# A change to a kernel

A Trainium2 kernel in raw Bass. Each change is traced through the code before it is run; then its result is given, and at the end why.

## The inputs

The reference program's inputs, by name, type and shape:

~~~text
x: float32 [4, 256, 256]
ctx_1024: float32 [4, 256, 128]
L0_xattn_in_proj_w: float32 [256, 128]
L0_xattn_conv_w: float32 [256, 4]
L0_xattn_conv_b: float32 [256]
L0_xattn_x_proj_w: float32 [40, 256]
L0_xattn_dt_proj_w: float32 [256, 8]
L0_xattn_dt_proj_b: float32 [256]
L0_xattn_A_log: float32 [256, 16]
L0_xattn_D: float32 [256]
L0_ffn_w_gate: float32 [1024, 256]
L0_ffn_w_up: float32 [1024, 256]
L0_ffn_w_down: float32 [256, 1024]
L1_xattn_in_proj_w: float32 [256, 128]
L1_xattn_conv_w: float32 [256, 1, 4]
L1_xattn_conv_b: float32 [256]
L1_xattn_x_proj_w: float32 [40, 256]
L1_xattn_dt_proj_w: float32 [256, 8]
L1_xattn_dt_proj_b: float32 [256]
L1_xattn_A_log: float32 [256, 16]
L1_xattn_D: float32 [256]
L1_ffn_gate_w: float32 [256, 8]
L1_ffn_w1: float32 [8, 256, 176]
L1_ffn_w3: float32 [8, 256, 176]
L1_ffn_w2: float32 [8, 176, 256]
~~~

## The kernel

This version passes the check below. Parts that the changes do not touch are left out, as marked.

~~~python
import numpy as np
import concourse.bass as bass
from concourse import mybir
from contextlib import ExitStack
P = 128
B, L, DX = 4, 256, 256
TOK = B * L
TT = L // P
DM, DI, DS, DR, DC = 128, 256, 16, 8, 4
HV = DI // P
NG, NM = 4, 4
GC = P // NG
W = NM * L
NPASS = 2 * B
BP = HV * NG
NBLK = NPASS * BP
NR = 8
KX = DX // P
HID = 1024
NE, EI = 8, 176
MOE = NE * EI
EPS = 1e-5
NPART = 3
PADW = DC - 1 + L
BIG = 1.0e18
ACT_FLOOR = -1e-15
UNITS = [(0, 0, 1), (0, 1, 1), (0, 2, 2), (1, 0, 2), (1, 2, 2)]
def pass_of(i):
    lay, b0, _ = UNITS[i]
    return lay * B + b0
def unit_of(p):
    return max(i for i in range(len(UNITS)) if pass_of(i) <= p)
def tiles_of(p):
    return HID // P if p < B else MOE // P
def groups_of(p):
    return (tiles_of(p) + 1) // 2
def group(p, j):
    return range(2 * j, min(2 * j + 2, tiles_of(p)))
def first_group(p):
    return sum(groups_of(i) for i in range(p))
HIDDEN_ON_POOL = ({1, 3}, {1, 3}, {1, 3}, {1, 3}, set(), set(), set(), set())
WEIGH_ON_POOL = {4, 5, 6}
def hidden_on_pool(p, j):
    return j in HIDDEN_ON_POOL[p]
def weigh_on_pool(p):
    return p in WEIGH_ON_POOL
CONV = ((-20, -20), (0, 1), (4, 6), (8, 10), (12, 14))
CONV_SILU = (-19, 2, 7, 11, 15)
PREP = dict(project_x=0, keep_x=1, project_dt=2, dt_abs=3, dt_exp=4, dt_ln=4, dt_more=4, lost=5, log=6, delta=7,
            delta_u=8)
PREP_AT = (-18, 3, 18, 50, 82)
GATE = dict(gate_stats=1, gate_aggr=2, gate_shift=2, gate_silu=5)
AFTER = dict(turn_y=3, add_y=4, ffn_stats=4, ffn_aggr=5, ffn_shift=5, ffn_norm=6, turn_x=7, keep_xt=7)
NET = 8
ROUTE = dict(route=9, top2=10, route_exp=11, route_w=12, turn_w=13, keep_w=14)
WEIGHT = 14
def schedule():
    at = {}
    def put(slot, *step):
        at.setdefault(slot, []).append(step)
    for i in range(len(UNITS)):
        for h in range(HV):
            put(CONV[i][h], "conv", i, h)
            put(CONV_SILU[i], "conv_silu", i, h)
        for name, off in PREP.items():
            put(PREP_AT[i] + off, name, i)
    for q in range(NPASS // 2):
        for name, off in GATE.items():
            put(32 * q + off, name, q)
    for p in range(NPASS):
        e = 16 * (p + 1)
        for name, off in AFTER.items():
            put(e + off, name, p)
        n, moe = groups_of(p), p >= B
        k = e + NET
        for j in range(n):
            put(k, "gate", p, j)
            put(k + 1, "tanh", p, j)
            put(k + 1, "silu", p, j)
            put(k + 1, "up", p, j)
            if hidden_on_pool(p, j):
                put(k + 2, "keep_up", p, j)
            put(k + 2, "hidden", p, j)
            if moe:
                r = max(e + WEIGHT + j, k + 2)
                put(r, "weight", p, j)
                if weigh_on_pool(p):
                    put(r + 1, "keep_weight", p, j)
                put(r + 1, "weigh", p, j)
            if (p, j) == (B - 1, n - 1):
                put(k + 1, "fetch", 0)
                put(k + 2, "fetch", 1)
            k += 2
        if moe:
            for name, off in ROUTE.items():
                put(e + off, name, p)
            k += 1
        for t in range(TT):
            put(k, "down", p, t)
            k += 2
        put(k, "add_down", p)
        if p == B - 1:
            put(k, "fetch", 2)
    return at
AT = schedule()
SLOTS = range(min(AT), max(AT) + 1)
READER = {"conv": "conv_silu", "project_x": "keep_x", "project_dt": "dt_more", "turn_y": "add_y", "turn_x": "keep_xt",
          "route": "top2", "turn_w": "keep_w", "gate": "silu", "up": "hidden", "weight": "weigh", "down": "add_down"}
def bank_uses():
    slot_of = {step: slot for slot, steps in AT.items() for step in steps}
    uses, ready, count = {}, [min(AT)] * 3, [0] * 7
    for slot in SLOTS:
        if slot == 2 * NBLK + 1:
            ready += [2 * NBLK - 1] * 4
        for kind, p, *at in AT.get(slot, []):
            if kind not in READER or (kind == "down" and at[0]):
                continue
            pair = kind == "project_dt"
            for i in range(2) if pair else at[:1] if kind != "down" else (None,):
                use = (kind, p) if i is None else (kind, p, i)
                reader = ("keep_weight" if kind == "weight" and weigh_on_pool(p) else
                          "keep_up" if kind == "up" and hidden_on_pool(p, at[0]) else READER[kind])
                b = ready.index(min(ready))
                uses[use] = (b, count[b])
                count[b] += 1
                ready[b] = slot_of[(reader, p) if pair or i is None else (reader,) + use[1:]]
            if not pair and kind != "down" and not at:
                use = (kind, p)
                b = ready.index(min(ready))
# ... lines 130 to 133 left out
USE = bank_uses()
def build(nc, x, ctx_t, in_proj_t, conv_w, channel, x_proj_t, dt_proj_t, a_log, w_gate_t, w_up_t, w_down_t,
          route_w, w1_t, w3_t, w2_t, sel_sum, ident, sel_weight, small, bc_rows, out):
    f32, bf16, u32 = mybir.dt.float32, mybir.dt.bfloat16, mybir.dt.uint32
    ALU, ACT = mybir.AluOpType, mybir.ActivationFunctionType
    ctx = ExitStack()
    with ctx:
        def sb(name, shape, dt=f32):
            return ctx.enter_context(nc.sbuf_tensor(name, shape, dt))
        def sem(name):
            return ctx.enter_context(nc.semaphore(name))
        xs = sb("xs", [P, TOK // P, DX])
        ctxt = sb("ctxt", [P, B, PADW])
        chan = sb("chan", [P, 2, HV, 3])
        xpr = sb("xpr", [P, 2, HV, DR + 2 * DS])
        dtp = sb("dtp", [DR, 2, HV, P])
# ... lines 150 to 166 left out
        xdbl = sb("xdbl", [DR + 2 * DS, 2 * L])
        mag = sb("mag", [P, HV, 2 * L])
        pos = sb("pos", [P, HV, 2 * L])
        val = sb("val", [P, 2, HV, 2 * L])
        spread = sb("spread", [P, HV, NG, 2, L])
        ring = sb("ring", [P, NR, NM, L])
# ... lines 173 to 201 left out
        hp = [ctx.enter_context(nc.psum_tensor(f"hp{i}", [P, NM, L], f32)) for i in range(2)]
        yps = ctx.enter_context(nc.psum_tensor("yps", [P, HV, L], f32))
        gen = [ctx.enter_context(nc.psum_tensor(f"gen{i}", [P, 2 * L], f32))[:] for i in range(3)]
# ... lines 205 to 207 left out
        in_taps1, in_ctx0, in_ctx1 = sem("in_taps1"), sem("in_ctx0"), sem("in_ctx1")
        in_w = [sem(f"in_{n}") for n in ("w1", "w3", "w2")]
        zeroed, wconv_made, a_exp, a_made, diag_made, selw_made = (sem(n) for n in (
            "zeroed", "wconv_made", "a_exp", "a_made", "diag_made", "selw_made"))
        bank_full = [sem(f"bank_full{i}") for i in range(7)]
        bank_read = [sem(f"bank_read{i}") for i in range(7)]
        mag_ready, exp_ready, ln_ready, more_ready = (sem(n) for n in (
            "mag_ready", "exp_ready", "ln_ready", "more_ready"))
        lost_ready, log_ready, delta_ready, du_ready = (sem(n) for n in (
            "lost_ready", "log_ready", "delta_ready", "du_ready"))
        bc_stored = sem("bc_stored")
        rep_in = [sem(f"rep_in{i}") for i in range(2)]
        spread_in = [[sem(f"spread_in{h}{g}") for g in range(NG)] for h in range(HV)]
        decayed, weighted, scanned, c_weighted, y_summed, y_gated = (sem(n) for n in (
            "decayed", "weighted", "scanned", "c_weighted", "y_summed", "y_gated"))
        half_set = sem("half_set")
        stats_made, aggregated, var_ready, rstd_ready, shift_ready = (
            [sem(f"{n}_{norm}") for norm in ("gate", "ffn")]
            for n in ("stats_made", "aggregated", "var_ready", "rstd_ready", "shift_ready"))
        gate_ready, ffn_normed, tanh_ready = (sem(n) for n in ("gate_ready", "ffn_normed", "tanh_ready"))
        routed, route_expd, weights_made = (sem(n) for n in ("routed", "route_expd", "weights_made"))
        weighed, pool_hidden, stored, dve_step = (sem(n) for n in ("weighed", "pool_hidden", "stored", "dve_step"))
        block = ctx.enter_context(nc.Block())
        def full(eng, use):
            b, n = USE[use]
            eng.wait_ge(bank_full[b], n + 1)
            return gen[b]
        def free(ins, use):
            ins.then_inc(bank_read[USE[use][0]], 1)
        def wait_read(eng, use):
            b, n = USE[use]
            eng.wait_ge(bank_read[b], n + 1)
        def block_of(k):
            p, r = divmod(k, BP)
            return (p, *divmod(r, NG))
        def group_use(n):
            p = max(i for i in range(NPASS) if first_group(i) <= n)
            return p, n - first_group(p)
        def pool_groups(p, j):
            before = sum(len(HIDDEN_ON_POOL[i]) for i in range(p))
            return before + sum(j is None or i <= j for i in HIDDEN_ON_POOL[p])
        def pool_weighed(p, j):
            return sum(groups_of(i) for i in sorted(WEIGH_ON_POOL) if i < p) + j + 1
        def wait_hidden(eng, p, j):
            if hidden_on_pool(p, j):
                eng.wait_ge(pool_hidden, pool_groups(p, j))
            else:
                wait_read(eng, ("up", p, j))
        def wait_final(eng, p, j):
            if p < B:
                wait_hidden(eng, p, j)
            elif weigh_on_pool(p):
                eng.wait_ge(weighed, pool_weighed(p, j))
            else:
                wait_read(eng, ("weight", p, j))
        def cols(i):
            _, b0, nb = UNITS[i]
            return slice(L * (b0 % 2), L * (b0 % 2) + L * nb)
        def ucols(i):
            _, b0, nb = UNITS[i]
            return slice(L * b0, L * (b0 + nb))
        def hidden_cols(p, j):
            return hid[:, p % 2, group(p, j)[0]:group(p, j)[-1] + 1, :]
        def wide(tile, p, j):
            return tile[:, 0:len(group(p, j)), :]
        def narrow(ps, p, j):
            return ps[:, 0:L * len(group(p, j))].rearrange("p (a n) -> p a n", n=L)
        def val_chain(eng, alu, i, stage):
            c, halves = cols(i), slice(0, HV)
            if stage == "lost":
                eng.wait_ge(more_ready, 2 * i + 1)
                if i == 0:
                    alu.scalar_tensor_tensor(out=val[:, 1, halves, c], in0=val[:, 1, halves, c], scalar=-1.0,
                                             in1=mag[:, halves, c], op0=ALU.add, op1=ALU.subtract)\
                        .then_inc(lost_ready, 1)
                else:
                    alu.tensor_tensor(val[:, 1, halves, c], val[:, 1, halves, c], mag[:, halves, c], ALU.add)\
                        .then_inc(lost_ready, 1)
            elif stage == "log":
                eng.wait_ge(ln_ready, i + 1)
                eng.wait_ge(lost_ready, i + 1)
                alu.tensor_tensor(val[:, 0, halves, c], val[:, 0, halves, c], val[:, 1, halves, c],
                                  ALU.add if i else ALU.subtract).then_inc(log_ready, 1)
            elif stage == "delta":
                eng.wait_ge(log_ready, i + 1)
                for h in range(HV):
                    wait_read(eng, ("project_dt", i, h))
                alu.tensor_tensor(val[:, 0, halves, c], val[:, 0, halves, c], pos[:, halves, c], ALU.add)\
                    .then_inc(delta_ready, 1)
            else:
                eng.wait_ge(delta_ready, i + 1)
                alu.tensor_tensor(val[:, 1, halves, c], val[:, 0, halves, c], u[:, UNITS[i][0], halves, ucols(i)],
                                  ALU.mult).then_inc(du_ready, 1)
                eng.wait_ge(du_ready, 2 * i + 1)
                nb = UNITS[i][2]
                alu.memset(val[:, 0, halves, c].rearrange("p h (b l) -> p h b l", b=nb)[:, :, :, 0:1], BIG)\
                    .then_inc(du_ready, 1)
        @block.sync
        def _(sync):
            sync.dma_start(taps[:, 0:HV], conv_w[0:1, 0:HV].to_broadcast([P, HV, DC, P])).then_inc(in_taps, 16)
            sync.dma_start(inp, in_proj_t).then_inc(in_proj, 16)
            sync.dma_start(ctxt[:, 0, DC - 1:], ctx_t[:, 0:L]).then_inc(in_ctx0, 16)
            sync.dma_start(xpr[:], x_proj_t).then_inc(in_par, 16)
            sync.dma_start(chan[:], channel).then_inc(in_par, 16)
            sync.dma_start(dtp[:], dt_proj_t).then_inc(in_par, 16)
            sync.dma_start(aneg[:], a_log).then_inc(in_par, 16)
            sync.dma_start(ctxt[:, 1:, DC - 1:], ctx_t[:, L:].rearrange("p (b l) -> p b l", b=B - 1))\
                .then_inc(in_ctx1, 16)
            sync.dma_start(taps[:, HV:], conv_w[0:1, HV:].to_broadcast([P, HV, DC, P])).then_inc(in_taps1, 16)
            sync.dma_start(idn[:], ident).then_inc(in_sel, 16)
            sync.dma_start(sely[:], sel_sum).then_inc(in_sel, 16)
            sync.dma_start(xs[:], x).then_inc(in_x, 16)
            sync.dma_start(selw32, sel_weight).then_inc(in_moe, 16)
            sync.dma_start(sml[:], small).then_inc(in_moe, 16)
            sync.dma_start(rw[:], route_w).then_inc(in_moe, 16)
            def store_bc(i):
                wait_read(sync, ("project_x", i))
                lay, _, nb = UNITS[i]
                sync.dma_start(bc_rows[lay, :, ucols(i)], xdbl[DR:, 0:L * nb]).then_inc(bc_stored, 16)
            def load_rep(p):
                lay, b = divmod(p, B)
                sync.wait_ge(bc_stored, 16 * (unit_of(p) + 1))
                if p >= 2:
                    sync.wait_ge(weighted, BP * (p - 1))
                    sync.wait_ge(c_weighted, BP * (p - 1))
                for i in range(NM):
                    src = bc_rows[lay, :, L * b:L * (b + 1)].rearrange("(q m i) l -> i q m l", q=2, i=NM)[i:i + 1]
                    sync.dma_start(bcrep[GC * i:GC * (i + 1), p % 2], src.to_broadcast([GC, 2, NM, L]))\
                        .then_inc(rep_in[p % 2], 16)
            def fill(p, h, g):
                b = p % B
                if p >= 1:
                    k = BP * (p - 1) + NG * h + g
                    sync.wait_ge(decayed, k + 1)
                    sync.wait_ge(weighted, k + 1)
                for i in range(NM):
                    sync.dma_start(spread[GC * i:GC * (i + 1), h, g],
                                   val[GC * g:GC * (g + 1), :, h, L * (b % 2):L * (b % 2 + 1)])\
                        .then_inc(spread_in[h][g], 16)
            for p in range(NPASS):
                if pass_of(unit_of(p)) == p:
                    store_bc(unit_of(p))
                load_rep(p)
                sync.wait_ge(du_ready, 2 * (unit_of(p) + 1))
                for h in range(HV):
                    for g in range(NG):
                        fill(p, h, g)
                if p == 0:
                    sync.dma_start(wg, w_gate_t).then_inc(in_ffn, 16)
                    sync.dma_start(wu, w_up_t).then_inc(in_ffn, 16)
                    sync.dma_start(wc[:, 0:HID // P, :], w_down_t).then_inc(in_ffn, 16)
            for p in range(B, NPASS):
                wait_read(sync, ("down", p))
# ... lines 361 to 364 left out
        def _(pe):
            def claim(use):
                b, n = USE[use]
                if n >= 1:
                    pe.wait_ge(bank_read[b], n)
                elif b >= 3:
                    pe.wait_ge(c_weighted, NBLK)
                return gen[b]
            def done(ins, use):
                ins.then_inc(bank_full[USE[use][0]], 1)
            def conv(i, h):
                lay, b0, nb = UNITS[i]
                pe.wait_ge(zeroed, 1)
                pe.wait_ge(in_ctx0, 16)
                if i >= 1:
                    pe.wait_ge(in_ctx1, 16)
                pe.wait_ge(wconv_made, lay * HV + h + 1)
                ps = claim(("conv", i, h))
                for k in range(DC):
                    last = nc.tensor.matmul(ps[:, 0:L * nb], wconv[:, lay * HV + h, k, :],
                                            ctxt[:, b0:b0 + nb, k:k + L], start=(k == 0), stop=(k == DC - 1))
                done(last, ("conv", i, h))
            def project_x(i):
                lay, _, nb = UNITS[i]
                for h in range(HV):
                    wait_read(pe, ("conv", i, h))
                pe.wait_ge(in_par, 64)
                ps = claim(("project_x", i))
                for h in range(HV):
                    last = nc.tensor.matmul(ps[0:DR + 2 * DS, 0:L * nb], xpr[:, lay, h, :], u[:, lay, h, ucols(i)],
                                            start=(h == 0), stop=(h == HV - 1))
                done(last, ("project_x", i))
            def project_dt(i):
                lay, _, nb = UNITS[i]
                wait_read(pe, ("project_x", i))
                for h in range(HV):
                    ps = claim(("project_dt", i, h))
                    done(nc.tensor.matmul(ps[:, 0:L * nb], dtp[:, lay, h, :], xdbl[0:DR, 0:L * nb],
                                          start=True, stop=True), ("project_dt", i, h))
            def sum_half(p, h):
                lay, b = divmod(p, B)
                n = 2 * p + h
                if n == 0:
                    pe.wait_ge(diag_made, 1)
                if n >= 1:
                    pe.wait_ge(y_gated, n)
                nc.tensor.matmul(yps[:, h, :], ddiag[:, lay * HV + h, :], u[:, lay, h, L * b:L * (b + 1)],
                                 start=True, stop=False, skip_group_check=True)
                pe.wait_ge(c_weighted, NG * (n + 1))
# ... lines 414 to 418 left out
            def turn_y(p):
                pe.wait_ge(y_gated, HV * (p + 1))
                ps = claim(("turn_y", p))
                for t in range(TT):
                    for h in range(HV):
                        last = nc.tensor.transpose(ps[:, t * DX + h * P:t * DX + (h + 1) * P],
                                                   sz[:, p % 2, h, t * P:(t + 1) * P], idn[:])
                done(last, ("turn_y", p))
            def turn_x(p):
                pe.wait_ge(ffn_normed, TT * (p + 1))
                ps = claim(("turn_x", p))
                for k in range(KX):
                    for t in range(TT):
                        last = nc.tensor.transpose(ps[:, k * L + t * P:k * L + (t + 1) * P],
                                                   xn[:, p % 2, t, k * P:(k + 1) * P], idn[:])
                done(last, ("turn_x", p))
            def route(p):
                wait_read(pe, ("turn_x", p))
                pe.wait_ge(in_moe, 48)
                ps = claim(("route", p))
                for t in range(TT):
                    for k in range(KX):
                        last = nc.tensor.matmul(ps[:, t * NE:(t + 1) * NE], xnt[:, p % 2, k, t * P:(t + 1) * P],
                                                rw[:, k, :], start=(k == 0), stop=(k == KX - 1))
                done(last, ("route", p))
            def turn_w(p):
                pe.wait_ge(weights_made, p - B + 1)
                ps = claim(("turn_w", p))
                for t in range(TT):
                    last = nc.tensor.transpose(ps[0:NPART * NE, t * P:(t + 1) * P],
                                               wprt[:, t].rearrange("p k e -> p (k e)"), idn[:])
                done(last, ("turn_w", p))
            def gate_or_up(p, j, which):
                if which == "gate" and j == 0:
                    wait_read(pe, ("turn_x", p))
                    if p == 0:
                        pe.wait_ge(in_ffn, 48)
                if p == B and j == 0:
                    pe.wait_ge(in_w[which == "up"], 16)
                w = ((wg, wu) if p < B else (w1, w3))[which == "up"]
                ps = claim((which, p, j))
                for a, t in enumerate(group(p, j)):
# ... lines 461 to 464 left out
            def weight(p, j):
                if j == 0:
                    pe.wait_ge(selw_made, 1)
                    wait_read(pe, ("turn_w", p))
                ps = claim(("weight", p, j))
                for a, t in enumerate(group(p, j)):
                    last = nc.tensor.matmul(ps[:, a * L:(a + 1) * L], selw[:, t * P:(t + 1) * P], wts[:],
                                            start=True, stop=True)
                done(last, ("weight", p, j))
            def down(p, t):
                if t == 0 and p == B:
                    pe.wait_ge(in_w[2], 16)
                ps = gen[USE[("down", p)][0]] if t else claim(("down", p))
                for j in range(groups_of(p)):
                    if t == 0:
                        wait_final(pe, p, j)
                    for k in group(p, j):
                        last = nc.tensor.matmul(ps[:, t * DX:(t + 1) * DX], hid[:, p % 2, k, t * P:(t + 1) * P],
                                                wc[:, k, :], start=(k == 0), stop=(k == tiles_of(p) - 1))
                if t == TT - 1:
                    done(last, ("down", p))
            for slot in SLOTS:
                n, r = divmod(slot - 9, 8)
                if r == 0 and 0 <= n < 2 * NPASS:
                    sum_half(*divmod(n, HV))
                for kind, p, *at in AT.get(slot, []):
                    if kind == "conv":
                        conv(p, *at)
                    elif kind == "project_x":
                        project_x(p)
                    elif kind == "project_dt":
                        project_dt(p)
                    elif kind == "turn_y":
                        turn_y(p)
                    elif kind == "turn_x":
                        turn_x(p)
                    elif kind == "route":
                        route(p)
                    elif kind == "turn_w":
                        turn_w(p)
                    elif kind == "gate" or kind == "up":
                        gate_or_up(p, at[0], kind)
                    elif kind == "weight":
                        weight(p, at[0])
                    elif kind == "down":
                        down(p, *at)
        @block.scalar
        def _(act):
            def conv_silu(i, h):
                ps = full(act, ("conv", i, h))
                lay, _, nb = UNITS[i]
                if i == 0 and h == 0:
                    act.wait_ge(in_par, 64)
                free(nc.scalar.activation(u[:, lay, h, ucols(i)], ps[:, 0:L * nb], ACT.Silu,
                                          bias=chan[:, lay, h, 0:1]), ("conv", i, h))
            def keep_x(i):
                if i >= 1:
                    act.wait_ge(bc_stored, 16 * i)
                ps = full(act, ("project_x", i))
                n = L * UNITS[i][2]
                free(nc.scalar.activation(xdbl[:, 0:n], ps[0:DR + 2 * DS, 0:n], ACT.Copy), ("project_x", i))
            def dt_abs(i):
                lay, _, nb = UNITS[i]
                if i >= 1:
                    act.wait_ge(lost_ready, i)
                for h in range(HV):
                    ps = full(act, ("project_dt", i, h))
                    nc.scalar.activation(mag[:, h, cols(i)], ps[:, 0:L * nb], ACT.Abs, bias=chan[:, lay, h, 1:2])\
                        .then_inc(mag_ready, 1)
            def dt_exp(i):
                act.wait_ge(mag_ready, HV * (i + 1))
                nc.scalar.activation(mag[:, :, cols(i)], mag[:, :, cols(i)], ACT.Exp, scale=-1.0).then_inc(exp_ready, 1)
            def dt_ln(i):
                act.wait_ge(exp_ready, i + 1)
                p = pass_of(i)
                for b in range(p, p + UNITS[i][2]):
                    if b >= 2:
                        for h in range(HV):
                            for g in range(NG):
                                act.wait_ge(spread_in[h][g], 16 * NM * (b - 1))
                nc.scalar.activation(val[:, 0, :, cols(i)], mag[:, :, cols(i)], ACT.Ln, bias=1.0).then_inc(ln_ready, 1)
            def dt_more(i):
                lay, _, nb = UNITS[i]
                nc.scalar.activation(val[:, 1, :, cols(i)], mag[:, :, cols(i)], ACT.Copy, bias=1.0)\
                    .then_inc(more_ready, 1)
                if i >= 1:
                    act.wait_ge(more_ready, 2 * i)
                    nc.scalar.activation(val[:, 1, :, cols(i)], val[:, 1, :, cols(i)], ACT.Copy, bias=1.0, scale=-1.0)\
                        .then_inc(more_ready, 1)
                    act.wait_ge(delta_ready, i)
                for h in range(HV):
                    ps = full(act, ("project_dt", i, h))
                    free(nc.scalar.activation(pos[:, h, cols(i)], ps[:, 0:L * nb], ACT.Relu, bias=chan[:, lay, h, 1:2]),
                         ("project_dt", i, h))
            def decay(k, part):
                p, h, g = block_of(k)
                if part == 0:
                    if k == 0:
                        act.wait_ge(a_made, 1)
                    if k >= 2:
                        act.wait_ge(c_weighted, k - 1)
                    act.wait_ge(spread_in[h][g], 16 * NM * (p + 1))
                for m in (2 * part, 2 * part + 1):
                    a = ((p // B * HV + h) * NG + g) * NM + m
                    ins = nc.scalar.activation(hp[k % 2][:, m, :], spread[:, h, g, 0, :], ACT.Exp, scale=aneg[:, a:a + 1])
                if part == 1:
                    ins.then_inc(decayed, 1)
            def fetch(i):
                w, to, use = ((w1_t, w1, ("gate", B - 1, groups_of(0) - 1)), (w3_t, w3, ("up", B - 1, groups_of(0) - 1)),
                              (w2_t, wc[:], ("down", B - 1)))[i]
                full(act, use)
                act.dma_start(to, w).then_inc(in_w[i], 16)
            def gate_silu(q):
                act.wait_ge(shift_ready[0], q + 1)
                if q >= 1:
                    full(act, ("turn_y", 2 * q - 1))
                for t in range(2 * TT):
                    a, h = divmod(t, HV)
                    nc.scalar.activation(sz[:, a, h, :], xs[:, 2 * TT * (q % 2) + t, :], ACT.Silu,
                                         bias=shift[0][:, t:t + 1], scale=rstd[0][:, t:t + 1]).then_inc(gate_ready, 1)
            def ffn_norm(p):
                act.wait_ge(shift_ready[1], p + 1)
                if p >= 2:
                    full(act, ("turn_x", p - 2))
                for t in range(TT):
                    nc.scalar.activation(xn[:, p % 2, t, :], xs[:, TT * (p % B) + t, :], ACT.Identity,
                                         bias=shift[1][:, t:t + 1], scale=rstd[1][:, t:t + 1]).then_inc(ffn_normed, 1)
            def keep_xt(p):
                if p >= 2:
                    full(act, ("up", p - 2, groups_of(p - 2) - 1))
                ps = full(act, ("turn_x", p))
                free(nc.scalar.activation(xnt[:, p % 2].rearrange("p k n -> p (k n)"), ps, ACT.Copy), ("turn_x", p))
            def tanh(p, j):
                n = first_group(p) + j
                ps = full(act, ("gate", p, j))
                if n >= 2:
                    wait_hidden(act, *group_use(n - 2))
                nc.scalar.activation(wide(th[:, n % 2], p, j), narrow(ps, p, j), ACT.Tanh, scale=0.5)\
                    .then_inc(tanh_ready, 1)
            def keep_up(p, j):
                i = pool_groups(p, j) - 1
                if i >= 2:
                    act.wait_ge(pool_hidden, i - 1)
                ps = full(act, ("up", p, j))
                free(nc.scalar.activation(wide(upc[:, i % 2], p, j), narrow(ps, p, j), ACT.Copy, scale=0.5), ("up", p, j))
            def keep_weight(p, j):
                n = pool_weighed(p, j) - 1
                if n >= 2:
                    act.wait_ge(weighed, n - 1)
                ps = full(act, ("weight", p, j))
                free(nc.scalar.activation(wide(wgt[:, n % 2], p, j), narrow(ps, p, j), ACT.Copy), ("weight", p, j))
            act.wait_ge(in_par, 64)
            nc.scalar.activation(aneg[:], aneg[:], ACT.Exp).then_inc(a_exp, 1)
            nc.scalar.preload_act_table_set("silu_and_others")
            for slot in SLOTS:
                k, part = divmod(slot + 2, 2)
                if 0 <= k < NBLK:
                    decay(k, part)
                for kind, p, *at in AT.get(slot, []):
                    if kind == "conv_silu":
                        conv_silu(p, *at)
                    elif kind == "keep_x":
                        keep_x(p)
                    elif kind == "dt_abs":
                        dt_abs(p)
                    elif kind == "dt_exp":
                        dt_exp(p)
                    elif kind == "dt_ln":
                        dt_ln(p)
                    elif kind == "dt_more":
                        dt_more(p)
                    elif kind == "fetch":
                        fetch(p)
                    elif kind == "gate_silu":
                        gate_silu(p)
                    elif kind == "ffn_norm":
                        ffn_norm(p)
                    elif kind == "keep_xt":
                        keep_xt(p)
                    elif kind == "keep_up":
                        keep_up(p, at[0])
                    elif kind == "keep_weight":
                        keep_weight(p, at[0])
                    elif kind == "tanh":
                        tanh(p, at[0])
                    elif kind == "route_exp":
                        act.wait_ge(routed, p - B + 1)
                        nc.scalar.activation(e21[:], d21[:], ACT.Exp).then_inc(route_expd, 1)
                    elif kind == "keep_w":
                        if p > B:
                            full(act, ("weight", p - 1, groups_of(p - 1) - 1))
                        ps = full(act, ("turn_w", p))
                        free(nc.scalar.activation(wts[:], ps[0:NPART * NE, 0:L], ACT.Copy), ("turn_w", p))
        @block.vector
        def _(dve):
            steps = [0]
            def then(ins):
                steps[0] += 1
                ins.then_inc(dve_step, 1)
                dve.wait_ge(dve_step, steps[0])
            def scan(k):
                p, h, g = block_of(k)
                dve.wait_ge(decayed, k + 1)
                dve.wait_ge(weighted, k + 1)
                tile = hp[k % 2][:].rearrange("p m l -> p (m l)")
                nc.vector.tensor_tensor_scan(tile, tile, ring[:, k % NR].rearrange("p m l -> p (m l)"), 0.0,
                                             ALU.mult, ALU.add).then_inc(scanned, 1)
            def times_c(k):
                p, h, g = block_of(k)
                dve.wait_ge(scanned, k + 1)
                nc.vector.tensor_tensor(ring[:, k % NR], hp[k % 2][:], bcrep[:, p % 2, 1], ALU.mult)\
                    .then_inc(c_weighted, 1)
            def gate_y(p, h):
                dve.wait_ge(y_summed, HV * p + h + 1)
                dve.wait_ge(gate_ready, 2 * TT * (p // 2 + 1))
                nc.vector.tensor_tensor(sz[:, p % 2, h, :], yps[:, h, :], sz[:, p % 2, h, :], ALU.mult)\
                    .then_inc(y_gated, 1)
            def stats(which, t0, n):
                for i in range(n):
                    nc.vector.bn_stats(bns[which][:, i, :], xs[:, t0 + i, :]).then_inc(stats_made[which], 1)
            def aggregate(which, n, times):
                for i in range(n):
                    dve.wait_ge(stats_made[which], n * times + i + 1)
                    nc.vector.bn_aggr(mv[which][:, i, :], bns[which][:, i, :]).then_inc(aggregated[which], 1)
                dve.wait_ge(aggregated[which], n * (times + 1))
                nc.vector.tensor_scalar(ve[which][:, 0:n], mv[which][:, 0:n, 1], EPS, None, ALU.add)\
                    .then_inc(var_ready[which], 1)
            def shifts(which, n, times):
                dve.wait_ge(rstd_ready[which], times + 1)
                nc.vector.scalar_tensor_tensor(out=shift[which][:, 0:n], in0=mv[which][:, 0:n, 0], scalar=-1.0,
                                               in1=rstd[which][:, 0:n], op0=ALU.mult, op1=ALU.mult)\
                    .then_inc(shift_ready[which], 1)
            def gate_stats(q):
                if q == 0:
                    dve.wait_ge(in_x, 16)
                else:
                    dve.wait_ge(gate_ready, 2 * TT * q)
                if q >= 2:
                    for p in range(2 * q - B, 2 * q - B + 2):
                        wait_read(dve, ("down", p))
                stats(0, 2 * TT * (q % 2), 2 * TT)
            def add_y(p):
                ps = full(dve, ("turn_y", p))
                rows = xs[:, TT * (p % B):TT * (p % B + 1), :].rearrange("p a b -> p (a b)")
                dve.wait_ge(gate_ready, 2 * TT * (p // 2 + 1))
                free(nc.vector.tensor_tensor(rows, ps, rows, ALU.add), ("turn_y", p))
            def ffn_stats(p):
                wait_read(dve, ("turn_y", p))
                if p >= 1:
                    dve.wait_ge(ffn_normed, TT * p)
                stats(1, TT * (p % B), TT)
            def silu(p, j):
                n = first_group(p) + j
                dve.wait_ge(tanh_ready, n + 1)
                ps = full(dve, ("gate", p, j))
                t = wide(th[:, n % 2], p, j)
                free(nc.vector.scalar_tensor_tensor(out=t, in0=t, scalar=1.0, in1=narrow(ps, p, j),
                                                    op0=ALU.add, op1=ALU.mult), ("gate", p, j))
            def hidden(p, j):
                n = first_group(p) + j
                if p >= 2 and j == 0:
                    full(dve, ("down", p - 2))
                wait_read(dve, ("gate", p, j))
                ps = full(dve, ("up", p, j))
                free(nc.vector.scalar_tensor_tensor(out=hidden_cols(p, j), in0=wide(th[:, n % 2], p, j), scalar=0.5,
                                                    in1=narrow(ps, p, j), op0=ALU.mult, op1=ALU.mult), ("up", p, j))
            def weigh(p, j):
                wait_hidden(dve, p, j)
                ps = full(dve, ("weight", p, j))
                free(nc.vector.tensor_tensor(hidden_cols(p, j), narrow(ps, p, j), hidden_cols(p, j), ALU.mult),
                     ("weight", p, j))
            def add_down(p):
                ps = full(dve, ("down", p))
                rows = xs[:, TT * (p % B):TT * (p % B + 1), :].rearrange("p a b -> p (a b)")
                dve.wait_ge(ffn_normed, TT * (p + 1))
                free(nc.vector.tensor_tensor(rows, ps, rows, ALU.add), ("down", p))
            def top2(p):
                ps = full(dve, ("route", p))
                ins = nc.vector.tensor_copy(lg[:].rearrange("p t e -> p (t e)"), ps[:, 0:TT * NE])
                free(ins, ("route", p))
                wait_read(dve, ("route", p))
                for t in range(TT):
                    ins = nc.vector.max(top[:, t, :], lg[:, t, :])
                then(ins)
                for t in range(TT):
# ... lines 750 to 752 left out
                if p > B:
                    dve.wait_ge(route_expd, p - B)
                nc.vector.tensor_tensor(d21[:], top[:, :, 1], top[:, :, 0], ALU.subtract).then_inc(routed, 1)
            def route_weights(p):
                dve.wait_ge(route_expd, p - B + 1)
                then(nc.vector.tensor_scalar(s21[:], e21[:], 1.0, None, ALU.add))
                then(nc.vector.reciprocal(p1[:], s21[:]))
                then(nc.vector.tensor_tensor(p2[:], e21[:], p1[:], ALU.mult))
# ... lines 761 to 764 left out
                then(ins)
                then(nc.vector.tensor_tensor(wtok[:], m1[:], m2[:], ALU.add))
                left = wtok[:]
                for k in range(NPART):
                    then(nc.vector.tensor_copy(whb[:, :, k, :], left))
                    if k < NPART - 1:
                        then(nc.vector.tensor_tensor(wr[:, :, k, :], left, whb[:, :, k, :], ALU.subtract))
                        left = wr[:, :, k, :]
                if p > B:
                    full(dve, ("turn_w", p - 1))
                nc.vector.tensor_copy(wprt[:], whb[:]).then_inc(weights_made, 1)
            def scale_taps(lay):
                dve.wait_ge((in_taps, in_taps1)[lay], 16)
                dve.wait_ge(in_proj, 16)
                for a in range(lay * HV, (lay + 1) * HV):
                    nc.vector.tensor_tensor(wconv[:, a], taps[:, a], inp[:, a, :].unsqueeze(1).to_broadcast([P, DC, P]),
                                            ALU.mult).then_inc(wconv_made, 1)
            def constants():
                dve.wait_ge(a_exp, 1)
                nc.vector.tensor_scalar(aneg[:], aneg[:], -1.0, ACT_FLOOR, ALU.mult, ALU.min).then_inc(a_made, 1)
                scale_taps(1)
                dve.wait_ge(in_sel, 32)
                dve.wait_ge(in_par, 64)
                for a in range(2 * HV):
                    ins = nc.vector.tensor_scalar(ddiag[:, a, :], idn[:], chan[:, a // HV, a % HV, 2:3], None, ALU.mult)
                ins.then_inc(diag_made, 1)
                dve.wait_ge(in_moe, 48)
                nc.vector.tensor_copy(selw[:], selw32).then_inc(selw_made, 1)
            nc.vector.memset(ctxt[:, :, 0:DC - 1], 0.0).then_inc(zeroed, 1)
            scale_taps(0)
            for slot in SLOTS:
                k, part = divmod(slot, 2)
                if 0 <= k < NBLK:
                    (times_c if part else scan)(k)
                if slot == -17:
                    constants()
                n, r = divmod(slot - 10, 8)
                if r == 0 and 0 <= n < 2 * NPASS:
                    gate_y(*divmod(n, HV))
                for kind, p, *at in AT.get(slot, []):
                    if kind in ("lost", "log", "delta", "delta_u") and p == 0:
                        val_chain(dve, nc.vector, p, kind)
                    elif kind == "gate_stats":
# ... lines 808 to 824 left out
                    elif kind == "silu":
                        silu(p, at[0])
                    elif kind == "hidden" and not hidden_on_pool(p, at[0]):
                        hidden(p, at[0])
                    elif kind == "weigh" and not weigh_on_pool(p):
                        weigh(p, at[0])
                    elif kind == "add_down":
                        add_down(p)
        @block.gpsimd
        def _(pool):
            def times_b(k):
                p, h, g = block_of(k)
                pool.wait_ge(spread_in[h][g], 16 * NM * (p + 1))
                if k % BP == 0:
                    pool.wait_ge(rep_in[p % 2], 16 * NM * (p // 2 + 1))
                if k == 0:
                    pool.wait_ge(selw_made, 1)
                if k >= NR:
                    pool.wait_ge(y_summed, (k - NR) // NG + 1)
                nc.gpsimd.tensor_tensor(ring[:, k % NR], spread[:, h, g, 1, :].unsqueeze(1).to_broadcast([P, NM, L]),
                                        bcrep[:, p % 2, 0], ALU.mult).then_inc(weighted, 1)
            def hidden(p, j):
                n = first_group(p) + j
                if p >= 2 and j == min(HIDDEN_ON_POOL[p]):
                    full(pool, ("down", p - 2))
                wait_read(pool, ("gate", p, j))
                wait_read(pool, ("up", p, j))
                nc.gpsimd.tensor_tensor(hidden_cols(p, j), wide(th[:, n % 2], p, j),
                                        wide(upc[:, (pool_groups(p, j) - 1) % 2], p, j), ALU.mult)\
                    .then_inc(pool_hidden, 1)
            def weigh(p, j):
                wait_hidden(pool, p, j)
                wait_read(pool, ("weight", p, j))
                nc.gpsimd.tensor_tensor(hidden_cols(p, j), wide(wgt[:, (pool_weighed(p, j) - 1) % 2], p, j),
                                        hidden_cols(p, j), ALU.mult).then_inc(weighed, 1)
            def power(which, n, times):
                pool.wait_ge(var_ready[which], times + 1)
                pool.wait_ge(half_set, 1)
                nc.gpsimd.tensor_tensor(rstd[which][:, 0:n], ve[which][:, 0:n], half[:, 0:n], ALU.pow)\
                    .then_inc(rstd_ready[which], 1)
            nc.gpsimd.memset(half[:], -0.5).then_inc(half_set, 1)
            for slot in SLOTS:
                k, part = divmod(slot + 4, 2)
                if part == 0 and 0 <= k < NBLK:
                    times_b(k)
                for kind, p, *at in AT.get(slot, []):
                    if kind in ("lost", "log", "delta", "delta_u") and p > 0:
                        val_chain(pool, nc.gpsimd, p, kind)
                    elif kind == "hidden" and hidden_on_pool(p, at[0]):
                        hidden(p, at[0])
                    elif kind == "weigh" and weigh_on_pool(p):
                        weigh(p, at[0])
                    elif kind == "gate_aggr":
# ... lines 878 to 880 left out
def kernel(**inputs):
# ... lines 882 to 887 left out
    def stacked(name, lay_out):
        return np.stack([lay_out(a[n + name]) for n in layers])
    def rows(w):
        return w.reshape(HV, P, -1).transpose(1, 0, 2)
    def k_tiles(w):
        return w.reshape(-1, P, w.shape[-1]).transpose(1, 0, 2)
    def by_block(w):
        w = w.reshape(HV, NG, GC, NM, NM)
        return w.transpose(4, 2, 0, 1, 3).reshape(P, HV * NG * NM)
# ... lines 897 to 918 left out
    arrays["small"] = np.tile(np.arange(NE, dtype=f), (P, 1))
    nc = bacc.Bacc("TRN2", target_bir_lowering=False, num_devices=1)
    arrays = {k: np.ascontiguousarray(v) for k, v in arrays.items()}
    args = [nc.dram_tensor(k, v.shape, mybir.dt.float32, kind="ExternalInput").ap() for k, v in arrays.items()]
    bc_rows = nc.dram_tensor("bc_rows", (2, 2 * DS, TOK), mybir.dt.float32, kind="Internal").ap()
    out = nc.dram_tensor("out", (P, TOK // P, DX), mybir.dt.float32, kind="ExternalOutput").ap()
# ... lines 925 to 928 left out
~~~

## The check

Each version is built for the chip and then run in the instruction-level simulator with its race detector on. The run must end, and the outputs must be finite and agree with the reference within bounds. A version can fail by a data race, a semaphore race, a deadlock, NaN or inf, wrong values, a read of memory that it has not written, or a refusal by the build. The simulator fills memory that was never written with NaN and refuses most reads of bytes that still belong to an earlier tile. The race detector takes semaphore waits and drains, with what follows from them, as order. Queue order serves between TensorE's matmuls and transposes, except in the row-tile case below; on another engine it does not order a compute instruction's write after an earlier compute instruction's read, whatever the distance. It also counts as data races, when nothing orders them, two engines on one PSUM bank and 32-partition quadrant, reads included; two matmuls from different row tiles of one tiling mode into one bank and quadrant; and two Pool instructions in which different Q7 cores both read or both write the same 16 partitions, the cores being counted from each operand's start partition. A wait on an engine's compute instruction covers its earlier compute instructions. Most reads of SBUF or PSUM bytes last written under another tensor's name are refused, padding included.

## Change 1, to the kernel above

~~~diff
--- before.py
+++ after.py
@@ -46,7 +46,7 @@
     return p in WEIGH_ON_POOL
 CONV = ((-20, -20), (0, 1), (4, 6), (8, 10), (12, 14))
 CONV_SILU = (-19, 2, 7, 11, 15)
-PREP = dict(project_x=0, keep_x=1, project_dt=2, dt_abs=3, dt_exp=4, dt_ln=4, dt_more=4, lost=5, log=6, delta=7,
+PREP = dict(project_x=0, keep_x=1, project_dt=2, dt_abs=3, dt_exp=4, dt_more=4, dt_ln=4, lost=5, log=6, delta=7,
             delta_u=8)
 PREP_AT = (-18, 3, 18, 50, 82)
 GATE = dict(gate_stats=1, gate_aggr=2, gate_shift=2, gate_silu=5)
@@ -275,19 +275,23 @@
         def val_chain(eng, alu, i, stage):
             c, halves = cols(i), slice(0, HV)
             if stage == "lost":
+                if i == 0:
+                    eng.wait_ge(exp_ready, 1)
+                    alu.tensor_scalar(val[:, 1, halves, c], mag[:, halves, c], 1.0, -1.0, ALU.add, ALU.add)\
+                        .then_inc(more_ready, 1)
+                    for h in range(HV):
+                        eng.wait_ge(mag_ready, h + 1)
+                        ps = full(eng, ("project_dt", 0, h))
+                        free(alu.tensor_scalar(pos[:, h, c], ps[:, 0:L], chan[:, 0, h, 1:2], 0.0, ALU.add, ALU.max),
+                             ("project_dt", 0, h))
                 eng.wait_ge(more_ready, 2 * i + 1)
-                if i == 0:
-                    alu.scalar_tensor_tensor(out=val[:, 1, halves, c], in0=val[:, 1, halves, c], scalar=-1.0,
-                                             in1=mag[:, halves, c], op0=ALU.add, op1=ALU.subtract)\
-                        .then_inc(lost_ready, 1)
-                else:
-                    alu.tensor_tensor(val[:, 1, halves, c], val[:, 1, halves, c], mag[:, halves, c], ALU.add)\
-                        .then_inc(lost_ready, 1)
+                alu.tensor_tensor(val[:, 1, halves, c], mag[:, halves, c], val[:, 1, halves, c],
+                                  ALU.add if i else ALU.subtract).then_inc(lost_ready, 1)
             elif stage == "log":
                 eng.wait_ge(ln_ready, i + 1)
                 eng.wait_ge(lost_ready, i + 1)
                 alu.tensor_tensor(val[:, 0, halves, c], val[:, 0, halves, c], val[:, 1, halves, c],
-                                  ALU.add if i else ALU.subtract).then_inc(log_ready, 1)
+                                  ALU.add).then_inc(log_ready, 1)
             elif stage == "delta":
                 eng.wait_ge(log_ready, i + 1)
                 for h in range(HV):
@@ -545,13 +549,13 @@
                 nc.scalar.activation(val[:, 0, :, cols(i)], mag[:, :, cols(i)], ACT.Ln, bias=1.0).then_inc(ln_ready, 1)
             def dt_more(i):
                 lay, _, nb = UNITS[i]
+                act.wait_ge(exp_ready, i + 1)
                 nc.scalar.activation(val[:, 1, :, cols(i)], mag[:, :, cols(i)], ACT.Copy, bias=1.0)\
                     .then_inc(more_ready, 1)
-                if i >= 1:
-                    act.wait_ge(more_ready, 2 * i)
-                    nc.scalar.activation(val[:, 1, :, cols(i)], val[:, 1, :, cols(i)], ACT.Copy, bias=1.0, scale=-1.0)\
-                        .then_inc(more_ready, 1)
-                    act.wait_ge(delta_ready, i)
+                act.wait_ge(more_ready, 2 * i)
+                nc.scalar.activation(val[:, 1, :, cols(i)], val[:, 1, :, cols(i)], ACT.Copy, bias=1.0, scale=-1.0)\
+                    .then_inc(more_ready, 1)
+                act.wait_ge(delta_ready, i)
                 for h in range(HV):
                     ps = full(act, ("project_dt", i, h))
                     free(nc.scalar.activation(pos[:, h, cols(i)], ps[:, 0:L * nb], ACT.Relu, bias=chan[:, lay, h, 1:2]),
@@ -631,7 +635,7 @@
                         dt_exp(p)
                     elif kind == "dt_ln":
                         dt_ln(p)
-                    elif kind == "dt_more":
+                    elif kind == "dt_more" and p > 0:
                         dt_more(p)
                     elif kind == "fetch":
                         fetch(p)
~~~

### Trace

1. Hunks in diff order.
 - `PREP`: `dt_more` and `dt_ln` trade places in the dict; both keep offset 4.
 - `val_chain`, "lost", i = 0: DVE now writes `val[:, 1]` from `mag` (`more_ready` +1), reads the two `project_dt` PSUM banks, writes `pos`, frees the banks. The final "lost" operation becomes `mag` minus or plus `val[:, 1]`.
 - "log": always ADD.
 - `dt_more`: gains `act.wait_ge(exp_ready, i + 1)` and loses its `if i >= 1`.
 - Scalar loop: `dt_more` runs only for `p > 0`.

2. Arithmetic. Unit 0 before: ((1+mag)-1)-mag, subtracted from the log. After: mag-((mag+1)-1), added to the log. These agree, since the negation is exact. For i >= 1, `val[:, 1]` holds 1-(1+mag), and adding `mag` only swaps operands. Values hold.

3. `more_ready` counts. Unit 0: DVE makes it 1, then waits for `2 * 0 + 1` = 1. Unit 1: ACT makes it 2, waits for `2 * i` = 2, makes it 3, and Pool waits for 3. Unit 4: ACT reaches 8, then 9, and Pool waits for 9. Could ACT's increment for unit 1 arrive before DVE's? `dt_abs(1)` at slot 6 has `act.wait_ge(lost_ready, i)` with i = 1, and DVE raises `lost_ready` only after its own `more_ready` wait. `dt_more(1)` is at slot 7, behind it, so the increments are ordered.

4. New DVE instructions, unit 0, slot -18+5 = -13.
 - `exp_ready` 1 covers the `mag` writes, because `dt_exp` waits `mag_ready` 2.
 - Does DVE share a PSUM bank with the `Abs` reads of ACT? `eng.wait_ge(mag_ready, h + 1)` comes before each read, and `full` waits for the matmul.
 - `chan` is loaded: `constants()` at slot -17 waited `in_par` 64 on DVE.
 - A PSUM tensor input with a [P,1] pointer scalar and an fp32 SBUF output is legal: the Trainium skill allows VectorE one PSUM tensor input and does not count pointer scalars.
 - `pos` is then read by "delta" after `wait_read` of both banks, which DVE itself frees. The `val[:, 1]` write is followed by the `more_ready` wait before its read.

5. Deadlock. DVE at -13 needs `dt_exp(0)`, in ACT slot -14, and PE `project_dt(0)` at -16. Neither needs DVE's slot -13. `bank_uses` (partly left out) still names `("dt_more", 0)` as reader at -14, one slot before the real read; a later claimant waits on `bank_read`, so an early estimate costs time only. PE's later claims do not hold back DVE's needed inputs, so no cycle appears.

6. The swap, facts. `schedule` puts items in dict order, so within the offset-4 slot of each unit after unit 0 ACT now runs `dt_more(i)` and then `dt_ln(i)`. `dt_ln` carries two waits: `exp_ready`, and the loop `act.wait_ge(spread_in[h][g], 16 * NM * (b - 1))`. The diff copies the first into `dt_more`. The second remains in `dt_ln`, now after `dt_more`'s writes to `val[:, 1, :, cols(i)]`.

7. What does the second wait protect? `fill` DMAs read `val[GC * g:GC * (g + 1), :, h, ...]`, both planes, index 1 among them. Unit 1 (b0 = 1, nb = 1): columns L:2L, never used before, and p = 1 gives no wait. Nothing is lost there.
 Unit 2 (0, 2, 2): `cols` is 0:2L, p = 2, b = 2 and 3, so the old order waited for `spread_in` at 64 and then 128 in all eight (h, g). That is the completion of the pass 0 and pass 1 fills. Now `val[:, 1, :, 0:512]` is written first.

8. Does another wait close it? `dt_more(2)` is at slot 18+4 = 22. ACT's loop runs `decay` first: divmod(24, 2) gives k = 12, part 0. ACT has therefore waited `spread_in[h][g]` >= 128 for k = 8..12: (0,0), (0,1), (0,2), (0,3), (1,0). Groups (1,1), (1,2), (1,3) of pass 1 are k = 13, 14, 15, at ACT slots 24, 26, 28. Those three fills read `val` partitions 32..127, h = 1, columns 256:512, which the first Copy overwrites.

9. Could an indirect chain reach those fills?
 - `decay(12)` waits `c_weighted` 11, hence `weighted` 11, hence Pool's `times_b` up to k = 10.
 - `dt_abs(2)` waits `lost_ready` 2, from Pool slot 8, where `times_b` has reached k = 6.
 - `keep_x(2)` waits `bc_stored` 32, whose DMA is issued before the pass 1 fills.
 - `project_dt(2)` on PE at slot 20 can inherit only from readers near slot 20, where DVE is at scan k = 10 and `weighted` 11.
 None reaches k = 13.
 Does waiting on (1,0) cover (1,1)? The fills for (1,1) to (1,3) are issued after it, and the Trainium skill's DMA page says completion is not FIFO per issuing engine. The fills' own `decayed` and `weighted` waits only permit their start. So an ACT write and a DMA read of the same SBUF bytes are unordered.

10. Other consequence of the swap: `dt_abs(2)` rewrites `mag` columns that `dt_ln(1)` reads, and `lost_ready` 2 no longer covers `dt_ln(1)`. It closes through `decay(8)` at slot 14: its `spread_in` of pass 1 follows `du_ready` 4, "delta", "log" and `ln_ready` 2. The same holds for unit 3 through `decay(16)` at slot 30.

11. Unit 3 repeats the fault: slot 54, k = 28, pass 3, h = 1, g = 0; groups 1 to 3 of pass 3 are not awaited. Unit 4 at slot 86 gives k = 44, pass 5, again (1,0).

12. Weighing. Unit 0's move to DVE is sound in values, counts and banks. The fault met first is the unit 2 Copy in `dt_more`, writing `val[:, 1]` with no order after the pass 1 fills of h = 1, g = 1..3. In time those DMAs probably end well before slot 22, so values would likely stay right, but the race detector judges by waits and none exists. The forecast is a data race.

Verdict before the run: it fails with a data race (chance of passing: 4 in 100).

### Result

The version failed with a data race.

~~~text
RaceCondition: Single-core race (core 0)
WRITE(val) without proper synchronization with prior op READ(val) that updates spread_in11 to 128, but this WRITE only waited on spread_in11 >= 64. The prior op is SDMA packets on HWDGE queue of SP (qSPDynamicHW) engines 0,1,2,3,4,5,6,7,8,9,10,11,12,13,14,15 (#83 on engine 0).
Prior Instruction I-153 :  SP DMACopy out=[dt.float32@spread_set+395776:[[4096, 32], [256, 2], [1, 256]]] in=[dt.float32@val_set+66304:[[2048, 32], [1024, 2], [1, 256]]] queue=qSPDynamicHW mode=Copy oob_is_err=True cce_op=AluOpType.bypass single_packet=False ant_dge_precooked=False  update:S[spread_in11]+=16
Current Instruction I-1923 : ACT Activation wait:S[exp_ready]>=3 out=[dt.float32@val_set+1024:[[2048, 128], [1, 1024]]] in=[dt.float32@mag_set:[[1024, 128], [1, 1024]], 1, 1, 0] func=ActivationFunctionType.Copy  update:S[more_ready]++1
~~~

## Trying a fix

Step 8 found it. `spread_in11` is group (1,1): I-153 is its pass 1 fill, raising it to 128, while I-1923, the first Copy of `dt_more(2)`, holds only 64. The `spread_in` loop must precede that Copy; moving it covers units 3 and 4 too.

~~~diff
--- before.py
+++ after.py
@@ -541,14 +541,14 @@
             def dt_ln(i):
                 act.wait_ge(exp_ready, i + 1)
+                nc.scalar.activation(val[:, 0, :, cols(i)], mag[:, :, cols(i)], ACT.Ln, bias=1.0).then_inc(ln_ready, 1)
+            def dt_more(i):
+                lay, _, nb = UNITS[i]
+                act.wait_ge(exp_ready, i + 1)
                 p = pass_of(i)
-                for b in range(p, p + UNITS[i][2]):
+                for b in range(p, p + nb):
                     if b >= 2:
                         for h in range(HV):
                             for g in range(NG):
                                 act.wait_ge(spread_in[h][g], 16 * NM * (b - 1))
-                nc.scalar.activation(val[:, 0, :, cols(i)], mag[:, :, cols(i)], ACT.Ln, bias=1.0).then_inc(ln_ready, 1)
-            def dt_more(i):
-                lay, _, nb = UNITS[i]
-                act.wait_ge(exp_ready, i + 1)
                 nc.scalar.activation(val[:, 1, :, cols(i)], mag[:, :, cols(i)], ACT.Copy, bias=1.0)\
                     .then_inc(more_ready, 1)
~~~

Both Copies and the later Ln now follow all eight waits. Unit 0 skips `dt_more`, but its `dt_ln` never needed them. The waits stay in the same ACT slots as before change 1, so no new cycle is expected. The remaining risk is a hidden fault of the swap or of the DVE work: `mag` reuse closes through the next pass's fills, and the `more_ready` counts hold. A pass is likely. Chance of passing: 89 in 100.

The patched version passed the check.

The run confirms that the moved loop closes the race and that no further fault shows in the check; the patched version was not run on a chip. The patch is a cure. It keeps the new order and gives up the Copies' start ahead of the awaited fills. The forecast's "all eight waits" is a miscount: for a unit with `nb` = 2 the loop makes sixteen waits, two on each of eight semaphores.

## Why change 1 failed

Before the change `dt_ln` ran first on ACT, so its `spread_in` waits covered both planes of `val`. Between a compute write and a DMA's read the check takes only waits and drains, with what follows from them, as order, and the Trainium skill's DMA page says that only the full semaphore count shows a DMA done. A chip could be harmed too: a late fill would spread overwritten values (not run).

The trace in hindsight. The forecast of a data race was right. Steps 8 and 9 decided it: the first found the fills that ACT had not awaited, the second excluded the indirect chains. Step 5 rested partly on the left-out lines of `bank_uses`, and step 12's estimate of when the DMAs end is a guess that no run shows. The patched version passed with the lines of steps 2 to 5 and the `mag` reuse of step 10 unchanged, so the check found no fault in them. Step 11's repeats in units 3 and 4 are the same fault; the moved loop removes them as well.

To carry over. When two steps on one in-order engine trade places, list the waits inside the step that used to come first and check which buffers of the other step they also protected, above all against DMA reads still in flight.
